# A change to a kernel

A Trainium2 kernel in Tile for eight cores. Each change is traced through the code before it is run; then its result is given, and at the end why.

## The inputs

From the reference program:

~~~python
kernel_name = 'mk_xattn_ffn_d2_seqx_r4_b75a77'
~~~

The reference program's inputs, by name, type and shape, before any split over the cores:

~~~text
x: bfloat16 [16, 256, 256]
ctx_1024: bfloat16 [16, 256, 256]
L0_ffn_gate_w: bfloat16 [256, 8]
L0_ffn_gate_b: bfloat16 [8]
L0_ffn_w1: bfloat16 [8, 256, 1024]
L0_ffn_b1: bfloat16 [8, 1024]
L0_ffn_w2: bfloat16 [8, 1024, 256]
L0_ffn_b2: bfloat16 [8, 256]
L1_xattn_w_q: bfloat16 [256, 256]
L1_xattn_w_kv: bfloat16 [512, 256]
L1_xattn_w_out: bfloat16 [256, 256]
L1_xattn_b_out: bfloat16 [256]
L1_ffn_w1: bfloat16 [1024, 256]
L1_ffn_b1: bfloat16 [1024]
L1_ffn_w2: bfloat16 [256, 1024]
L1_ffn_b2: bfloat16 [256]
~~~

## The kernel

This version passes the check below.

~~~python
import ml_dtypes
import numpy as np
from concourse import mybir
F32 = mybir.dt.float32
BF16 = mybir.dt.bfloat16
U32 = mybir.dt.uint32
F16 = mybir.dt.float16
ACTF = mybir.ActivationFunctionType
OP = mybir.AluOpType
AX = mybir.AxisListType
H, DK, D, E, FF, HID = 16, 16, 256, 8, 1024, 1024
EPS = 1e-5
def input_shard_spec():
    every = ("core_a", "core_b", "hbm")
    return {"x": (every, None, None), "ctx_1024": (every, None, None)}
def kernel(tc, ins, outs):
    nc = tc.nc
    V, S, G, T = nc.vector, nc.scalar, nc.gpsimd, nc.tensor
    out = outs[0]
    from contextlib import ExitStack
    with ExitStack() as stack, ExitStack() as stack2:
        cpool = stack.enter_context(tc.tile_pool(name="consts", bufs=1))
        wk = stack.enter_context(tc.tile_pool(name="work", bufs=2))
        ps = stack.enter_context(tc.psum_pool(name="psum", bufs=1))
        def const(shape, dt, name):
            return cpool.tile(shape, dt, name=name)
        xf = ins["x"][:, :, :].flatten_outer_dims()
        cf = ins["ctx_1024"][:, :, :].flatten_outer_dims()
        xsb = const([128, 4, D], BF16, "xsb")
        csb = const([128, 4, D], BF16, "csb")
        ctxT = const([128, 2, 512], BF16, "ctxT")
        wqT = const([128, 2, D], BF16, "wqT")
        wkvT = const([128, 2, 2 * D], BF16, "wkvT")
        woT = const([128, 2, D], BF16, "woT")
        w1fT = const([128, 2, HID], BF16, "w1fT")
        w2fT = const([128, 8, D], BF16, "w2fT")
        b1T = const([128, 1, 64], BF16, "b1T")
        par = (np.arange(128) // 16) % 2
        cst = np.concatenate([np.stack([1.0 - par, par], 1), np.tile(np.arange(8.0), (128, 1)),
                              np.full((128, 4), -0.5)], 1).astype(np.float32)
        cst_t = nc.inline_tensor(cst, name="c_misc")
        ident_t = nc.inline_tensor(np.eye(128).astype(ml_dtypes.bfloat16), name="c_ident")
        heads = np.arange(128) // 16
        same_t = nc.inline_tensor(np.concatenate([heads[:, None] == np.arange(8)[None], heads[:, None] == heads[None]],
                                                 1).astype(ml_dtypes.bfloat16), name="c_heads")
        same = const([128, 136], BF16, "same")
        cm = const([128, 14], F32, "cm")
        pmask, iota8, mhalf = cm[:, 0:2], cm[:, 2:10], cm[:, 10:14]
        identb = const([128, 128], BF16, "identb")
        gw = const([128, 2, E], BF16, "gw")
        gb = const([128, E], BF16, "gb")
        b2e = const([E, D], BF16, "b2e")
        bo = const([128, D], BF16, "bo")
        b2f = const([128, D], BF16, "b2f")
        b1f = const([128, HID], BF16, "b1f")
        w1_sb = [const([128, 2, FF], BF16, f"w1_{e}") for e in range(E)]
        w2_sb = [const([128, 8, D], BF16, f"w2_{e}") for e in range(E)]
        v0 = const([128, 4, H, 17], BF16, "v0")
        v1 = const([128, 4, H, 17], BF16, "v1")
        zero = const([128, 512], BF16, "zero")
        junk = const([128, 1], F32, "junk")
        low = const([128, 1], F32, "low")
        high = const([128, 1], F32, "high")
        ones = const([128, 128], BF16, "ones")
        ones8 = const([128, 128], BF16, "ones8")
        def load_expert(e):
            nc.sync.dma_start(out=w1_sb[e][:], in_=ins["L0_ffn_w1"][e, :, :].rearrange("(c p) f -> p c f", p=128))
            nc.sync.dma_start(out=w2_sb[e][:], in_=ins["L0_ffn_w2"][e, :, :].rearrange("(c p) d -> p c d", p=128))
        def load_rows(q, dst, src, hb):
            q.dma_start(out=dst[:, 2 * hb:2 * hb + 2, :],
                        in_=src[hb * 256:(hb + 1) * 256, :].rearrange("(b p) d -> p b d", p=128))
        G.memset(b1f[:], 0.0)
        load_rows(nc.sync, xsb, xf, 0)
        nc.sync.dma_start_transpose(out=ctxT[:], in_=cf)
        nc.scalar.dma_start(out=cm[:], in_=cst_t[:])
        nc.scalar.dma_start(out=identb[:], in_=ident_t[:])
        load_rows(nc.scalar, csb, cf, 0)
        load_rows(nc.scalar, xsb, xf, 1)
        load_rows(nc.scalar, csb, cf, 1)
        nc.sync.dma_start_transpose(out=wkvT[:], in_=ins["L1_xattn_w_kv"][:, :])
        nc.sync.dma_start_transpose(out=wqT[:], in_=ins["L1_xattn_w_q"][:, :])
        nc.sync.dma_start(out=gw[:], in_=ins["L0_ffn_gate_w"][:, :].rearrange("(c p) e -> p c e", p=128))
        nc.sync.dma_start(out=gb[:], in_=ins["L0_ffn_gate_b"][:].partition_broadcast(128))
        nc.sync.dma_start_transpose(out=b1T[:], in_=ins["L0_ffn_b1"][:, :].rearrange("e (c p) -> (e c) p", p=128))
        load_expert(0)
        load_expert(1)
        nc.sync.dma_start(out=same[:], in_=same_t[:])
        nc.sync.dma_start(out=b2e[:], in_=ins["L0_ffn_b2"][:, :])
        nc.sync.dma_start(out=bo[:], in_=ins["L1_xattn_b_out"][:].partition_broadcast(128))
        nc.sync.dma_start(out=b2f[:], in_=ins["L1_ffn_b2"][:].partition_broadcast(128))
        nc.sync.dma_start(out=b1f[0:1, :], in_=ins["L1_ffn_b1"][:].unsqueeze(0))
        for e in range(2, E):
            load_expert(e)
        nc.sync.dma_start_transpose(out=woT[:], in_=ins["L1_xattn_w_out"][:, :])
        nc.sync.dma_start_transpose(out=w1fT[:], in_=ins["L1_ffn_w1"][:, :])
        nc.sync.dma_start_transpose(out=w2fT[:], in_=ins["L1_ffn_w2"][:, :])
        x1 = const([128, 4, D], F32, "x1")
        acc = const([128, 4, D], F32, "acc")
        x3 = x1
        send = [const([128, D], BF16, f"send{i}") for i in range(4)]
        k1T = const([128, 2, 512], BF16, "k1T")
        w2q = const([128, 8, D], F16, "w2q")
        bqh = const([128, D], F16, "bqh")
        b1c = const([128, 64], F32, "b1c")
        def mm(shape, dt=F32):
            return ps.tile(shape, dt, name="mm", tag="mm", bufs=2)
        def ln_stats(src, nb, mv, i):
            if i == 0:
                mv.append(wk.tile([128, nb, 6], F32, name="st", tag="st"))
                mv.append(wk.tile([128, nb, 2], F32, name="mv", tag="mv"))
            V.bn_stats(out=mv[0][:, i, :], in_=src[:, i, :])
            V.bn_aggr(out=mv[1][:, i, :], in_=mv[0][:, i, :])
        def layernorm(src, nb, dst, scale=1.0, mv=None):
            if mv is None:
                mv = []
                for i in range(nb):
                    ln_stats(src, nb, mv, i)
            mv = mv[1]
            rs = wk.tile([128, nb], F32, name="rs", tag="rs")
            G.tensor_scalar(out=rs[:], in0=mv[:, :, 1], scalar1=EPS, scalar2=scale ** -2, op0=OP.add, op1=OP.mult)
            G.tensor_tensor(out=rs[:], in0=rs[:], in1=mhalf[:, :nb], op=OP.pow)
            for i in range(nb):
                V.tensor_scalar(out=dst[:, i, :], in0=src[:, i, :], scalar1=mv[:, i, 0:1], scalar2=rs[:, i:i + 1],
                                op0=OP.subtract, op1=OP.mult)
        def transposes(src, nb):
            t = mm([128, 1024], BF16)
            for c in range(2):
                for i in range(nb):
                    o = (c * nb + i) * 128
                    T.transpose(t[:, o:o + 128], src[:, i, c * 128:(c + 1) * 128], identb[:])
            return t[:, :2 * nb * 128].rearrange("p (c n) -> p c n", c=2)
        def masked(psrc, qm):
            for c in range(2):
                for k in range(2):
                    V.tensor_scalar(out=qm[c][:, k, :], in0=psrc[:, c, :], scalar1=pmask[:, k:k + 1],
                                    scalar2=None, op0=OP.mult)
        def warm(func):
            S.activation(out=junk[:], in_=pmask[:, 0:1], func=func)
        def qtiles(nq):
            return [wk.tile([128, 2, nq], BF16, name=f"qm{c}", tag=f"qm{c}", bufs=3) for c in range(2)]
        def quant43(src, dst, shape, how):
            u = wk.tile(shape, F32, name="fq_u", tag="fqu", bufs=3)
            s = wk.tile(shape, F32, name="fq_s", tag="fqs", bufs=3)
            if how == "w":
                V.scalar_tensor_tensor(out=u[:], in0=src, scalar=-1.0, in1=src, op0=OP.mult, op1=OP.max)
                V.tensor_scalar(out=u[:], in0=u[:], scalar1=2.0 ** -6, scalar2=2.0 ** 28, op0=OP.max, op1=OP.mult)
                V.scalar_tensor_tensor(out=s[:], in0=src, scalar=2.0 ** 8, in1=u[:], op0=OP.mult, op1=OP.add)
            else:
                if "a" in how:
                    S.activation(out=u[:], in_=src, func=ACTF.Relu, scale=2.0 ** 20, bias=low[:])
                    S.activation(out=u[:], in_=u[:], func=ACTF.Identity, bias=high[:])
                else:
                    V.tensor_scalar(out=u[:], in0=src, scalar1=2.0 ** 2, scalar2=2.0 ** 20, op0=OP.max, op1=OP.mult)
                V.scalar_tensor_tensor(out=s[:], in0=src, scalar=0.0, in1=u[:], op0=OP.max, op1=OP.add)
            (G if "p" in how else V).tensor_tensor(out=dst, in0=s[:], in1=u[:], op=OP.subtract)
        def attention(qm, kT, vaug, b0, nb, avs, busy=0):
            nq = nb * 128
            kc, vb = (b0 // 2) * 256, (b0 // 2) * 2
            units = [(c, rp, kb) for c in range(2) for rp in range(2) for kb in range(2)]
            exs = {}
            def qk(u):
                c, rp, kb = units[u]
                sc = ps.tile([128, 2, 512], F32, name="sc", tag="sc", bufs=2)
                for j in range(2):
                    r = (2 * rp + j) * 32
                    T.matmul(sc[:, j, :2 * nq], lhsT=kT[r:r + 32, c, kc + kb * 128:kc + kb * 128 + 128],
                             rhs=qm[c][r:r + 32, :, :], start=True, stop=True)
                ex = wk.tile([128, 2, 512], BF16, name="ex", tag="ex", bufs=3)
                S.activation(out=ex[:, :, :2 * nq], in_=sc[:, :, :2 * nq], func=ACTF.Exp, scale=0.25)
                exs[u] = ex
            def av(u):
                c, rp, kb = units[u]
                ex = exs.pop(u)
                if u == 0:
                    for i in range(nb):
                        avs.append(ps.tile([128, 512], F32, name=f"av{i}", tag="av", bufs=2)[:, :])
                for j in range(2):
                    for par in range(2):
                        h = c * 8 + (2 * rp + j) * 2 + par
                        for i in range(nb):
                            T.matmul(avs[i][:, h * 17:(h + 1) * 17],
                                     lhsT=ex[:, j, par * nq + i * 128:par * nq + (i + 1) * 128],
                                     rhs=vaug[:, vb + kb, h, :], start=(u == 0 and j == 0 and par == 0),
                                     stop=(u == 7 and j == 1 and par == 1), skip_group_check=True)
                for _ in range(busy):
                    T.matmul(avs[0][:, 272:512], lhsT=zero[:, 0:128], rhs=zero[:, 0:240], start=False, stop=False,
                             skip_group_check=True)
            return [(lambda u=u: qk(u), lambda u=u: av(u)) for u in range(8)]
        def safe_attention(qm, kT, vaug, b0, nb, avs, busy=0):
            kc, vb = (b0 // 2) * 256, (b0 // 2) * 2
            def head(h):
                c, r = h // 8, (h % 8) // 2 * 32
                if h == 0:
                    for i in range(nb):
                        avs.append(ps.tile([128, 512], F32, name=f"sav{i}", tag="av", bufs=2)[:, :])
                for i in range(nb):
                    sc = mm([128, 256])
                    T.matmul(sc[:], lhsT=qm[c][r:r + 32, h % 2, i * 128:(i + 1) * 128], rhs=kT[r:r + 32, c, kc:kc + 256],
                             start=True, stop=True)
                    nm = wk.tile([128, 1], F32, name="nm", tag="nm")
                    V.reduce_max(out=nm[:], in_=sc[:], axis=AX.X)
                    V.tensor_scalar(out=nm[:], in0=nm[:], scalar1=-0.25, scalar2=None, op0=OP.mult)
                    pr = wk.tile([128, 256], BF16, name="pr", tag="pr")
                    S.activation(out=pr[:], in_=sc[:], func=ACTF.Exp, scale=0.25, bias=nm[:])
                    t = ps.tile([128, 2, 128], BF16, name="spt", tag="sc", bufs=2)
                    for kb in range(2):
                        T.transpose(t[:, kb, :], pr[:, kb * 128:(kb + 1) * 128], identb[:])
                    pT = wk.tile([128, 2, 128], BF16, name="pT", tag="pT")
                    V.tensor_copy(out=pT[:], in_=t[:])
                    for kb in range(2):
                        T.matmul(avs[i][:, h * 17:(h + 1) * 17], lhsT=pT[:, kb, :], rhs=vaug[:, vb + kb, h, :],
                                 start=(h == 0 and kb == 0), stop=(h == H - 1 and kb == 1), skip_group_check=True)
            return [lambda h=h: head(h) for h in range(H)]
        def normalize(avs, dsts):
            rcs = []
            for av in avs:
                a = av[:, :H * 17].rearrange("p (h d) -> p h d", d=17)
                rcs.append(wk.tile([128, H, 1], F32, name="rc", tag="rc"))
                V.reciprocal(out=rcs[-1][:], in_=a[:, :, 16:17])
            for av, rc, dst in zip(avs, rcs, dsts):
                a = av[:, :H * 17].rearrange("p (h d) -> p h d", d=17)
                V.tensor_tensor(out=dst, in0=a[:, :, 0:16], in1=rc[:].to_broadcast([128, H, 16]), op=OP.mult)
        def attn0(g, attention=attention):
            b0, nb = 2 * g, 2
            xn = wk.tile([128, nb, D], BF16, name="xn", tag="xn")
            layernorm(xsb[:, b0:b0 + nb, :], nb, xn)
            qm = qtiles(nb * 128)
            avs = []
            def begin():
                masked(transposes(xn, nb), qm)
            def end():
                nrm = [wk.tile([128, H, 16], F32, name="nrm", tag="nrm") for _ in range(nb)]
                normalize(avs, [n[:] for n in nrm])
                for i in range(nb):
                    V.tensor_tensor(out=x1[:, b0 + i, :], in0=nrm[i][:].rearrange("p h d -> p (h d)"),
                                    in1=xsb[:, b0 + i, :], op=OP.add)
            return [begin], attention(qm, ctxT, v0, b0, nb, avs, 2 * g), [end]
        def prep_kv():
            def kstep(oc):
                p = ps.tile([128, 2, 512], F32, name="kp", tag="sc", bufs=2)[:, 0, :]
                for c in range(2):
                    T.matmul(p, lhsT=wkvT[:, c, oc * 128:(oc + 1) * 128], rhs=ctxT[:, c, :],
                             start=(c == 0), stop=(c == 1))
                S.activation(out=k1T[:, oc, :], in_=p, func=ACTF.Copy)
            def vstep(b):
                p = mm([128, D])
                for c in range(2):
                    T.matmul(p[:], lhsT=ctxT[:, c, b * 128:(b + 1) * 128], rhs=wkvT[:, c, D:],
                             start=(c == 0), stop=(c == 1))
                V.tensor_copy(out=v1[:, b, :, 0:16], in_=p[:].rearrange("p (h d) -> p h d", h=H))
            return [lambda: kstep(0), lambda: kstep(1)] + [lambda b=b: vstep(b) for b in range(4)]
        def prep_ffn():
            def wstep(k):
                quant43(w2fT[:, 2 * k:2 * k + 2, :], w2q[:, 2 * k:2 * k + 2, :], [128, 2, 256], "w")
            return [lambda k=k: wstep(k) for k in range(4)]
        def route(b0, nb):
            st = {}
            nq = nb * 128
            w = wk.tile([128, nb, E], F32, name="wr", tag="wr")
            xT = wk.tile([128, 2, nq], BF16, name="xT", tag="xT")
            def ln():
                xnf = wk.tile([128, nb, D], F32, name="xnf", tag="xnf", bufs=1)
                layernorm(x1[:, b0:b0 + nb, :], nb, xnf)
                st["hi"] = hi = wk.tile([128, nb, D], BF16, name="hi", tag="xn")
                st["lo"] = lo = wk.tile([128, nb, D], BF16, name="lo", tag="lo", bufs=1)
                V.tensor_copy(out=hi[:], in_=xnf[:])
                V.tensor_tensor(out=lo[:], in0=xnf[:], in1=hi[:], op=OP.subtract)
            def thi():
                V.tensor_copy(out=xT[:], in_=transposes(st["hi"], nb))
            def tlo():
                st["xTl"] = xTl = wk.tile([128, 2, nq], BF16, name="xTl", tag="xTl", bufs=1)
                V.tensor_copy(out=xTl[:], in_=transposes(st["lo"], nb))
            def logits():
                lgp = mm([128, nb, E])
                for i in range(nb):
                    k = 0
                    for src in (xT, st["xTl"]):
                        for c in range(2):
                            T.matmul(lgp[:, i, :], lhsT=src[:, c, i * 128:(i + 1) * 128], rhs=gw[:, c, :],
                                     start=(k == 0), stop=(k == 3))
                            k += 1
                lg = wk.tile([128, nb, E], F32, name="lg", tag="lg")
                V.tensor_tensor(out=lg[:], in0=lgp[:], in1=gb[:].unsqueeze(1).to_broadcast([128, nb, E]), op=OP.add)
                m1 = wk.tile([128, nb, 8], F32, name="m1", tag="m1")
                i1 = wk.tile([128, nb, 8], U32, name="i1", tag="i1")
                fi = wk.tile([128, nb, 2], F32, name="fi", tag="fi")
                oh = wk.tile([128, nb, E], F32, name="oh", tag="oh")
                for i in range(nb):
                    V.max(out=m1[:, i, :], in_=lg[:, i, :])
                    V.max_index(out=i1[:, i, :], in_max=m1[:, i, :], in_values=lg[:, i, :])
                V.tensor_copy(out=fi[:], in_=i1[:, :, 0:2])
                dd = wk.tile([128, nb], F32, name="dd", tag="dd")
                V.tensor_tensor(out=dd[:], in0=m1[:, :, 1], in1=m1[:, :, 0], op=OP.subtract)
                st["dd"], st["fi"], st["oh"] = dd, fi, oh
            def weights():
                dd, fi, oh = st["dd"], st["fi"], st["oh"]
                th = wk.tile([128, nb], F32, name="th", tag="th")
                S.activation(out=th[:], in_=dd[:], func=ACTF.Tanh, scale=0.5)
                w1c = wk.tile([128, nb], F32, name="w1c", tag="w1c")
                w2c = wk.tile([128, nb], F32, name="w2c", tag="w2c")
                V.tensor_scalar(out=w1c[:], in0=th[:], scalar1=-0.5, scalar2=0.5, op0=OP.mult, op1=OP.add)
                V.tensor_scalar(out=w2c[:], in0=th[:], scalar1=0.5, scalar2=0.5, op0=OP.mult, op1=OP.add)
                for i in range(nb):
                    V.tensor_scalar(out=oh[:, i, :], in0=iota8, scalar1=fi[:, i, 0:1], scalar2=w1c[:, i:i + 1],
                                    op0=OP.is_equal, op1=OP.mult)
                    V.tensor_scalar(out=w[:, i, :], in0=iota8, scalar1=fi[:, i, 1:2], scalar2=w2c[:, i:i + 1],
                                    op0=OP.is_equal, op1=OP.mult)
                V.tensor_tensor(out=w[:], in0=w[:], in1=oh[:], op=OP.add)
                st["wb"] = wb = wk.tile([128, nb, E], BF16, name="wb", tag="wb")
                V.tensor_copy(out=wb[:], in_=w[:])
            def bias():
                t = mm([128, 1024], BF16)
                for i in range(nb):
                    T.transpose(t[:E, i * 128:(i + 1) * 128], st["wb"][:, i, :], identb[:])
                st["wT"] = wT = wk.tile([E, nq], BF16, name="wT", tag="wT")
                V.tensor_copy(out=wT[:], in_=t[:E, :nq])
            def bias2():
                p = mm([128, nb, D])
                for i in range(nb):
                    T.matmul(p[:, i, :], lhsT=st["wT"][:, i * 128:(i + 1) * 128], rhs=b2e[:], start=True, stop=True)
                V.tensor_tensor(out=acc[:, b0:b0 + nb, :], in0=p[:], in1=acc[:, b0:b0 + nb, :], op=OP.add)
            return xT, w, [ln, thi, tlo, logits, weights], [bias, bias2]
        def moe(b0, nb, xT, w):
            nq = nb * 128
            hs = {}
            def stage1(e, t):
                if t == 0:
                    hs[e] = wk.tile([128, 8, nq], BF16, name="hT", tag="hT")
                p = ps.tile([128, 4, nq], F32, name="hp", tag="sc", bufs=2)
                for j in range(4):
                    fc = t * 4 + j
                    for c in range(2):
                        T.matmul(p[:, j, :], lhsT=w1_sb[e][:, c, fc * 128:(fc + 1) * 128], rhs=xT[:, c, :],
                                 start=(c == 0), stop=(c == 1))
                for j in range(4):
                    fc = t * 4 + j
                    S.activation(out=hs[e][:, fc, :], in_=p[:, j, :], func=ACTF.Gelu,
                                 bias=b1c[:, e * 8 + fc:e * 8 + fc + 1])
            def stage2(e, i):
                p = mm([128, D])
                for fc in range(8):
                    T.matmul(p[:], lhsT=hs[e][:, fc, i * 128:(i + 1) * 128], rhs=w2_sb[e][:, fc, :],
                             start=(fc == 0), stop=(fc == 7))
                V.scalar_tensor_tensor(out=acc[:, b0 + i, :], in0=p[:], scalar=w[:, i, e:e + 1],
                                       in1=(acc if e else x1)[:, b0 + i, :], op0=OP.mult, op1=OP.add)
            steps = []
            for e in range(E):
                for t in range(2):
                    steps.append(lambda e=e, t=t: stage1(e, t))
                    if e and (e < E - 1 or nb == 1):
                        if t < nb:
                            steps.append(lambda e=e, t=t: stage2(e - 1, t))
                    elif e and t:
                        steps.append(lambda e=e: stage2(e - 1, 0))
            steps.append(lambda: stage2(E - 1, 0))
            for e in (E - 2, E - 1):
                for i in range(1, nb):
                    steps.append(lambda e=e, i=i: stage2(e, i))
            return steps
        def attn1(b0, nb, attention=attention, busy=2):
            nq = nb * 128
            qm = qtiles(nq)
            st = {}
            avs = []
            def stats(i):
                ln_stats(acc[:, b0:b0 + nb, :], nb, st.setdefault("mv", []), i)
            def ln():
                st["xn"] = xn = wk.tile([128, nb, D], BF16, name="xn2", tag="xn2", bufs=2)
                layernorm(acc[:, b0:b0 + nb, :], nb, xn, 1.0, st["mv"])
                for i in range(nb):
                    G.tensor_tensor(out=acc[:, b0 + i, :], in0=acc[:, b0 + i, :], in1=bo[:], op=OP.add)
            def tr():
                st["xT"] = xT = wk.tile([128, 2, nq], BF16, name="x2T", tag="x2T", bufs=2)
                V.tensor_copy(out=xT[:], in_=transposes(st["xn"], nb))
            def q():
                p = mm([128, 2, nq])
                for oc in range(2):
                    for c in range(2):
                        T.matmul(p[:, oc, :], lhsT=wqT[:, c, oc * 128:(oc + 1) * 128], rhs=st["xT"][:, c, :],
                                 start=(c == 0), stop=(c == 1))
                masked(p[:], qm)
            def nrm():
                st["o"] = o = wk.tile([128, nb, D], BF16, name="o", tag="o")
                normalize(avs, [o[:, i, :].rearrange("p (h d) -> p h d", h=H) for i in range(nb)])
            def otr():
                st["oT"] = oT = wk.tile([128, 2, nq], BF16, name="oT", tag="oT", bufs=2)
                V.tensor_copy(out=oT[:], in_=transposes(st["o"], nb))
            def oproj():
                pp = mm([128, nb, D])
                for i in range(nb):
                    for c in range(2):
                        T.matmul(pp[:, i, :], lhsT=st["oT"][:, c, i * 128:(i + 1) * 128], rhs=woT[:, c, :],
                                 start=(c == 0), stop=(c == 1))
                V.tensor_tensor(out=x3[:, b0:b0 + nb, :], in0=pp[:], in1=acc[:, b0:b0 + nb, :], op=OP.add)
            return [lambda i=i: stats(i) for i in range(nb)] + [ln, tr, q], attention(qm, k1T, v1, b0, nb, avs, busy), [nrm, otr, oproj]
        def ffn1(b0, nb, how):
            nq = nb * 128
            st = {}
            def ln():
                st["xn"] = xn = wk.tile([128, nb, D], BF16, name="xn3", tag="xn3", bufs=2)
                layernorm(x3[:, b0:b0 + nb, :], nb, xn, 256.0)
            def tr():
                st["xT"] = xT = wk.tile([128, 2, nq], BF16, name="x3T", tag="x3T", bufs=3)
                if b0:
                    S.activation(out=xT[:], in_=transposes(st["xn"], nb), func=ACTF.Copy)
                else:
                    V.tensor_copy(out=xT[:], in_=transposes(st["xn"], nb))
            def up(i, t):
                if i == 0 and t == 0:
                    st["hq"] = wk.tile([128, 8, nq], F16, name="hq", tag="hq", bufs=2)
                tok = slice(i * 128, (i + 1) * 128)
                p = ps.tile([128, 2, 512], F32, name="up", tag="sc", bufs=2)[:, 0, :] if t == 0 else \
                    ps.tile([128, 512], F32, name="up", tag="av", bufs=2)[:, :]
                p = p.rearrange("p (j q) -> p j q", j=4)
                for j in range(4):
                    fc = 4 * t + j
                    for c in range(2):
                        T.matmul(p[:, j, :], lhsT=w1fT[:, c, fc * 128:(fc + 1) * 128], rhs=st["xT"][:, c, tok],
                                 start=(c == 0), stop=False)
                    T.matmul(p[:, j, :], lhsT=b1f[:, fc * 128:(fc + 1) * 128], rhs=ones8[:], start=False, stop=True)
                quant43(p, st["hq"][:, 4 * t:4 * t + 4, tok], [128, 4, 128], how[2 * i + t])
            def down(i):
                p = mm([128, D])
                for fc in range(8):
                    T.matmul(p[:], lhsT=st["hq"][:, fc, i * 128:(i + 1) * 128], rhs=w2q[:, fc, :],
                             start=(fc == 0), stop=(fc == 7))
                y = wk.tile([128, D], F16, name="y", tag="y")
                V.scalar_tensor_tensor(out=y[:], in0=p[:], scalar=2.0 ** -16, in1=bqh[:], op0=OP.mult, op1=OP.add)
                V.tensor_tensor(out=send[b0 + i][:], in0=y[:], in1=x3[:, b0 + i, :], op=OP.add)
            return [ln, tr], [lambda i=i, t=t: up(i, t) for i in range(nb) for t in range(2)], \
                [lambda i=i: down(i) for i in range(nb)]
        def run(steps):
            for f in steps:
                f()
        def idle(n, tag="mm"):
            p = ps.tile([128, 2, 512], F32, name="idle", tag="sc", bufs=2)[:, 0, :] if tag == "sc" else mm([128, 512])
            for _ in range(n):
                T.matmul(p[:, :256], lhsT=zero[:, 0:128], rhs=zero[:, 0:256], start=True, stop=True)
        def place(main, at, first=0):
            for k, f in enumerate(main):
                if k < first:
                    continue
                for h in at.pop(k, []):
                    h()
                f()
            for k in sorted(at):
                run(at[k])
        def pipe(units, ahead=2):
            steps = [u[0] for u in units[:ahead]]
            for k, u in enumerate(units):
                if k + ahead < len(units):
                    steps.append(units[k + ahead][0])
                steps.append(u[1])
            return steps
        gstat = const([128, 3], BF16, "gstat")
        gvf = const([128, 16], BF16, "gvf")
        gall = const([128, 8, 16], BF16, "gall")
        gint = const([128, 1], mybir.dt.int32, "gint")
        def guard():
            st = {}
            def squares(j):
                st[j] = sq = wk.tile([128, 1024], BF16, name="sq", tag="ex", bufs=3)
                k = (csb, k1T)[j][:].rearrange("p a b -> p (a b)")
                G.tensor_tensor(out=sq[:], in0=k, in1=k, op=OP.mult)
            def norms0():
                n = wk.tile([128, 64], F32, name="gn0", tag="gn0", bufs=1)
                V.reduce_sum(out=n[:], in_=st[0][:].rearrange("p (h d) -> p h d", d=16), axis=AX.X)
                V.reduce_max(out=gstat[:, 1:2], in_=n[:], axis=AX.X)
            def norms1(c):
                if c == 0:
                    st["n"] = wk.tile([8, 2], F32, name="gn", tag="gn", bufs=1)
                p = mm([8, 512])
                T.matmul(p[:], lhsT=same[:, 0:8], rhs=st[1][:, c * 512:(c + 1) * 512], start=True, stop=True)
                V.reduce_max(out=st["n"][:, c:c + 1], in_=p[:], axis=AX.X)
            def gram():
                p = mm([128, 2, 128])
                for oc in range(2):
                    for c in range(2):
                        T.matmul(p[:, oc, :], lhsT=wqT[:, c, oc * 128:(oc + 1) * 128],
                                 rhs=wqT[:, c, oc * 128:(oc + 1) * 128], start=(c == 0), stop=(c == 1))
                st["g"] = gm = wk.tile([128, 2, 128], BF16, name="gm", tag="gm", bufs=1)
                for oc in range(2):
                    V.tensor_tensor(out=gm[:, oc, :], in0=p[:, oc, :], in1=same[:, 8:136], op=OP.mult)
            def gram2():
                p = mm([128, 2, 128])
                for oc in range(2):
                    T.matmul(p[:, oc, :], lhsT=st["g"][:, oc, :], rhs=st["g"][:, oc, :], start=True, stop=True)
                ab = wk.tile([128, 2, 128], F32, name="gab", tag="gab", bufs=1)
                V.tensor_copy(out=ab[:], in_=p[:])
                V.scalar_tensor_tensor(out=ab[:], in0=ab[:], scalar=-1.0, in1=ab[:], op0=OP.mult, op1=OP.max)
                r = wk.tile([128, 2], F32, name="gr", tag="gr", bufs=1)
                V.reduce_sum(out=r[:], in_=ab[:], axis=AX.X)
                V.tensor_tensor(out=gstat[:, 0:1], in0=r[:, 0:1], in1=r[:, 1:2], op=OP.max)
            def rows():
                V.reduce_max(out=gstat[0:8, 2:3], in_=st["n"][:], axis=AX.X)
                p = mm([1, 3, 128])
                for j in range(3):
                    T.matmul(p[:, j, :], lhsT=gstat[:, j:j + 1], rhs=identb[:], start=True, stop=True)
                m = wk.tile([1, 3], F32, name="gm3", tag="gm3", bufs=1)
                V.reduce_max(out=m[:], in_=p[:], axis=AX.X)
                V.tensor_tensor(out=m[:, 0:1], in0=m[:, 0:1], in1=m[:, 2:3], op=OP.mult)
                V.tensor_tensor(out=m[:, 0:1], in0=m[:, 0:1], in1=m[:, 2:3], op=OP.mult)
                V.tensor_scalar(out=m[:, 0:1], in0=m[:, 0:1], scalar1=9e4, scalar2=None, op0=OP.is_le)
                V.tensor_scalar(out=m[:, 1:2], in0=m[:, 1:2], scalar1=300.0, scalar2=m[:, 0:1], op0=OP.is_le,
                                op1=OP.mult)
                st["v"] = v = wk.tile([1, 16], BF16, name="gv", tag="gv", bufs=1)
                V.tensor_scalar(out=v[:], in0=m[:, 1:2].to_broadcast([1, 16]), scalar1=-1.0, scalar2=1.0, op0=OP.mult,
                                op1=OP.add)
            def spread():
                p = mm([128, 16])
                T.matmul(p[:], lhsT=ones[0:1, 0:128], rhs=st["v"][:], start=True, stop=True)
                V.tensor_copy(out=gvf[:], in_=p[:])
                inc = cc.remote_dma_broadcast_einops(gall[:], gvf[:], remote_sem=cc.sems[4], repeat="R p f -> S p R f")
                cc.wait_inc(cc.sems[4], inc, acquire=[gall[:]])
            def flag():
                m = wk.tile([128, 1], F32, name="gf", tag="gf", bufs=1)
                V.reduce_max(out=m[:], in_=gall[:].rearrange("p r f -> p (r f)"), axis=AX.X)
                V.tensor_copy(out=gint[:], in_=m[:])
            return [lambda: squares(0), lambda: squares(1), norms0, gram, gram2, lambda: norms1(0), lambda: norms1(1), rows,
                    spread, flag]
        def redo():
            for g in range(2):
                a, m, e = attn0(g, safe_attention)
                run(a + m + e)
                xT, w, ra, rb = route(2 * g, 2)
                run(ra + moe(2 * g, 2, xT, w) + rb)
                a, m, e = attn1(2 * g, 2, safe_attention)
                run(a + m + e)
                a, u, d = ffn1(2 * g, 2, [""] * 4)
                run(a + u + d)
            with tc.collective(replica_groups=[list(range(8))], shared_outs=[e[:] for e in every], sems=4) as cc:
                for k in range(4):
                    gather(cc, k)
        every = [const([128, 8, D], BF16, f"every{b}") for b in range(4)]
        of = out[:, :, :].flatten_outer_dims().rearrange("(r b p) d -> p r b d", p=128, b=4)
        def gather(cc, b):
            inc = cc.remote_dma_broadcast_einops(every[b][:], send[b][:], remote_sem=cc.sems[b],
                                                 repeat="R p f -> S p R f")
            cc.wait_inc(cc.sems[b], inc, acquire=[every[b][:]])
            for h in range(2):
                q = nc.scalar if b == 3 and h else nc.sync
                q.dma_start(out=of[:, 4 * h:4 * h + 4, b], in_=every[b][:, 4 * h:4 * h + 4])
        def start():
            V.memset(zero[:], 0.0)
            V.memset(ones[:], 1.0)
            G.memset(ones8[:], 256.0)
            G.memset(low[:], -2.0 ** 22)
            G.memset(high[:], 2.0 ** 22)
            G.memset(gstat[:], 0.0)
            G.memset(v0[:, :, :, 16:17], 1.0)
            p = mm([128, 512])
            for _ in range(9):
                T.matmul(p[:], lhsT=zero[:, 0:128], rhs=zero[:], start=True, stop=True)
        def vcopy(g):
            c4 = csb[:, 2 * g:2 * g + 2, :].rearrange("p b (h d) -> p b h d", h=H)
            G.tensor_copy(out=v0[:, 2 * g:2 * g + 2, :, 0:16], in_=c4)
        with tc.manual_schedule(engines={mybir.EngineType.PE, mybir.EngineType.Activation,
                                         mybir.EngineType.Pool}):
            with tc.manual_schedule(engines={mybir.EngineType.DVE}):
                start()
                kv = prep_kv()
                a0b, a0m, a0e = attn0(0)
                vcopy(0)
                run(a0b)
                run(kv[:2])
                a1b, a1m, a1e = attn0(1)
                vcopy(1)
                G.tensor_copy(out=b1c[:], in_=b1T[:, 0, :])
                G.tensor_copy(out=bqh[:], in_=b2f[:])
                G.memset(v1[:, :, :, 16:17], 1.0)
                xT0, w0, r0a, r0b = route(0, 2)
                place(pipe(a0m + a1m), {
                    2: kv[2:4], 8: a1b, 18: a0e, 20: r0a[:1], 30: r0a[1:2]})
            warm(ACTF.Gelu)
            run(a1e)
            xT1, w1_, r1a, r1b = route(2, 2)
            pf = prep_ffn()
            gd = guard()
            m0 = moe(0, 2, xT0, w0)
            m1 = moe(2, 2, xT1, w1_)
            r0a[2]()
            idle(4, "sc")
            place(m0, {1: r0a[3:4], 2: r0a[4:], 5: r1a[:1], 7: r0b[:1], 8: r0b[1:], 9: r1a[1:2],
                       10: r1a[2:3], 11: r1a[3:4], 12: r1a[4:], 17: r1b[:1], 19: kv[4:5], 21: kv[5:],
                       13: gd[:1] + pf[:1], 16: pf[1:2], 18: gd[1:2] + pf[2:3], 20: pf[3:4], 22: gd[2:3], 25: gd[3:4],
                       28: gd[4:5]})
            q0b, q0m, q0e = attn1(0, 2)
            f0a, f0u, f0d = ffn1(0, 2, ["ap", "ap", "ap", "ap"])
            t1b, t1m, t1e = attn1(2, 2)
            f1a, f1u, f1d = ffn1(2, 2, ["", "ap", "ap", ""])
            run(q0b[:3])
            cc = stack2.enter_context(tc.collective(replica_groups=[list(range(8))], shared_outs=[e[:] for e in every + [gall]],
                                                    sems=5))
            m1[0]()
            n = len(m1) - 1
            units = pipe(q0m + t1m)
            place(m1[1:], {5: q0b[3:4], 7: q0b[4:5], 8: [r1b[1]], 11: gd[5:6], 14: gd[6:7], 17: gd[7:8], 22: gd[8:9],
                           n - 3: [lambda: warm(ACTF.Exp)] + units[:2], n - 2: t1b[:1]})
            run(t1b[1:3])
            place(units, {11: t1b[3:4], 13: t1b[4:5], 18: q0e[:1] + [lambda: idle(10)], 21: q0e[1:2],
                          23: q0e[2:3] + f0a[:1], 30: f0a[1:2]}, 2)
            t1e[0]()
            f0u[0]()
            t1e[1]()
            f0u[1]()
            t1e[2]()
            f1a[0]()
            run(f0u[2:])
            f0d[0]()
            gather(cc, 0)
            f1a[1]()
            idle(6)
            run(f1u[:2])
            f0d[1]()
            gather(cc, 1)
            run(f1u[2:])
            idle(2)
            f1d[0]()
            gather(cc, 2)
            idle(2)
            f1d[1]()
            gather(cc, 3)
            stack2.close()
            gd[9]()
        with tc.If(nc.values_load(gint[0:1, 0:1], min_val=0, max_val=1)):
            redo()
~~~

## The check

Each version is built for the chip and then run in the instruction-level simulator with its race detector on. The run must end, and the outputs must be finite and agree with the reference within bounds. A version can fail by a data race, a semaphore race, a deadlock, NaN or inf, wrong values, a read of memory that it has not written, or a refusal by the build. The simulator fills memory that was never written with NaN and refuses most reads of bytes that still belong to an earlier tile. Tile gives a tile its slot at its first write; tiles of one tag take their slots in the order in which the code first writes them, while other ready work may be reordered; a deadlock over slots is found when the kernel is built.

## Change 1, to the kernel above

~~~diff
--- before.py
+++ after.py
@@ -234,7 +234,7 @@
                 for i in range(nb):
                     V.tensor_tensor(out=x1[:, b0 + i, :], in0=nrm[i][:].rearrange("p h d -> p (h d)"),
                                     in1=xsb[:, b0 + i, :], op=OP.add)
-            return [begin], attention(qm, ctxT, v0, b0, nb, avs, 2 * g), [end]
+            return [begin], attention(qm, ctxT, v0, b0, nb, avs, 1), [end]
         def prep_kv():
             def kstep(oc):
                 p = ps.tile([128, 2, 512], F32, name="kp", tag="sc", bufs=2)[:, 0, :]
@@ -456,10 +456,11 @@
         gvf = const([128, 16], BF16, "gvf")
         gall = const([128, 8, 16], BF16, "gall")
         gint = const([128, 1], mybir.dt.int32, "gint")
-        def guard():
+        def guard(after):
             st = {}
             def squares(j):
                 st[j] = sq = wk.tile([128, 1024], BF16, name="sq", tag="ex", bufs=3)
+                G.tensor_copy(out=sq[:, 0:8], in_=after[:, 0, :])
                 k = (csb, k1T)[j][:].rearrange("p a b -> p (a b)")
                 G.tensor_tensor(out=sq[:], in0=k, in1=k, op=OP.mult)
             def norms0():
@@ -570,17 +571,16 @@
                 G.memset(v1[:, :, :, 16:17], 1.0)
                 xT0, w0, r0a, r0b = route(0, 2)
                 place(pipe(a0m + a1m), {
-                    2: kv[2:4], 8: a1b, 18: a0e, 20: r0a[:1], 30: r0a[1:2]})
+                    2: kv[2:4], 8: a1b, 18: a0e, 20: r0a[:1], 26: r0a[1:3], 30: r0a[3:4]})
             warm(ACTF.Gelu)
+            r0a[4]()
             run(a1e)
             xT1, w1_, r1a, r1b = route(2, 2)
             pf = prep_ffn()
-            gd = guard()
+            gd = guard(w1_)
             m0 = moe(0, 2, xT0, w0)
             m1 = moe(2, 2, xT1, w1_)
-            r0a[2]()
-            idle(4, "sc")
-            place(m0, {1: r0a[3:4], 2: r0a[4:], 5: r1a[:1], 7: r0b[:1], 8: r0b[1:], 9: r1a[1:2],
+            place(m0, {4: r0b[:1], 5: r1a[:1], 8: r0b[1:], 9: r1a[1:2],
                        10: r1a[2:3], 11: r1a[3:4], 12: r1a[4:], 17: r1b[:1], 19: kv[4:5], 21: kv[5:],
                        13: gd[:1] + pf[:1], 16: pf[1:2], 18: gd[1:2] + pf[2:3], 20: pf[3:4], 22: gd[2:3], 25: gd[3:4],
                        28: gd[4:5]})
~~~

### Trace

1. The diff, in order.
 - `attn0` passes `busy` 1 instead of `2 * g`. This touches tag "av" columns 272:512 and `zero`.
 - `guard(after)` with `G.tensor_copy(out=sq[:, 0:8], in_=after[:, 0, :])` adds a Pool write of tag "ex" and a Pool read of tag "wr".
 - The first `place` runs `r0a[1:3]` at 26 and `r0a[3:4]` at 30, touching tags "mm", "xT", "xTl", "lg", "m1", "i1", "fi", "dd".
 - `r0a[4]()` now follows `warm(ACTF.Gelu)`, touching "th", "w1c", "w2c", "oh", "wr", "wb".
 - `guard(w1_)` supplies the new argument.
 - The separate `r0a[2]()` and `idle(4, "sc")` go. `r0b[:1]` moves from 7 to 4, and the entries at 1 and 2 vanish.

2. Busy matmuls. Each unit of both groups now issues one `T.matmul(avs[0][:, 272:512], lhsT=zero[:, 0:128], rhs=zero[:, 0:240], start=False, ...)`. Group 0 formerly had none and group 1 had two. Does group 0 read an unwritten `zero`, or disturb its sums? `V.memset(zero[:], 0.0)` is the first line of `start()`, ahead of all attention. Heads occupy h*17 for h = 0..15, so columns 0..271; 272..511 is disjoint and ends with the 512-element bank. In unit 0 the `start=True` matmul (j=0, par=0) of `avs[0]` comes before the busy one. The Trainium skill's PSUM page says a matmul without the first flag overwrites where the bit is clear and adds where it is set, so these columns receive zero on the first trip and zero again later, and no bits of columns 0..271 are cleared. `normalize` reads `av[:, :H * 17]` only. In unit 7 the busy matmul follows the last `stop=True`; the read in `end` comes later in code on the same bank and is tracked as a dependency. `safe_attention` accepts `busy` and ignores it. No fault here.

3. Step indices of the first `place`. `pipe(a0m + a1m)` has 16 units: steps 0 and 1 are qk0, qk1; step 2+2k is qk(k+2) and 3+2k is av k for k up to 13; step 28 is qk15, 29 av13, 30 av14, 31 av15. av7 is step 17. Helpers run before their index, so `a0e` at 18 follows av7, `r0a[0]` at 20 follows it, 26 is before qk14, and 30 is before av14. Both keys are below 32 and are popped in order.

4. Producers for `thi`, `tlo`, `logits`. `ln` at 20 writes `st["hi"]` and `st["lo"]` from `x1[:, 0:2]`, which `a0e` wrote at 18. `thi` writes `xT`, `tlo` writes `xTl`, and `logits` at 30 reads `xT`, `st["xTl"]`, `gw`, `gb`. The dictionary keys exist when the Python runs, and the two DMAs for `gw` and `gb` are issued near the kernel's head. No read precedes its writer.

5. With DVE now in manual order for `tlo` and `logits`, can PE and DVE block each other? "mm" has two slots. Tiles ahead of `thi` are the warm-up tile, group 0's transposes, two `vstep` tiles and group 1's transposes, each consumed by DVE lines placed before step 20. Then `thi` takes one slot and `tlo` the next. `lgp` takes the slot freed by `V.tensor_copy(out=xT[:], ...)`, a DVE line ahead of it. PE waits at the logits matmul for the `xTl` copy, which waits for transposes earlier on PE. Every edge points backward in code, so there is no cycle.

6. Could the other engines close a loop at that point? The DVE chain in `logits` needs only `lgp` and `gb`. PE goes on to av14, which needs an `ex` tile from ACT; its exp needs qk14, ahead of it on PE. The "av" slots for group 1 need `a0e`'s `normalize`, placed at 18 on DVE, and av8 is step 19. Pool's `rs` lines for `ln` follow the vcopies and the two bias copies, whose sources are DMAs. This closes as well.

7. Slots of single-buffer tags. "lo", "xTl" and "xnf" have one buffer. Route 0's `xnf` dies in `ln`, `lo` at the `tlo` transposes, and `xTl` at the logits matmuls. Route 1's first writes are at 5 (`ln`) and 10 (`tlo`) of `m0`, after those deaths. "xn" is written in the order xn0, xn1, hi0, hi1 with two slots; hi0 needs xn0 dead, which step 0's transposes gave, and hi1 needs xn1 dead, at step 8. These hold.

8. `r0a[4]()` after `warm(ACTF.Gelu)`. It reads `dd`, `fi`, `oh` from `st`, set by `logits` at 30. ACT runs the junk Gelu, then Tanh on `dd`, then later Gelus. Does ACT at Tanh wait for something behind it on ACT? `dd` comes from DVE work that needs exps already issued at most. `oh` is allocated in `logits` but first written in `weights`, before `w + oh`. `run(a1e)` then uses "rc" and "nrm", none of them held by `weights`.

9. `m0`'s order. Indices: 0 s1(0,0), 1 s1(0,1), 2 s1(1,0), 3 s2(0,0), 4 s1(1,1), 5 s2(0,1), 6 s1(2,0), 7 s2(1,0), 8 s1(2,1). s2(0,0) needs `w` of route 0, written by `weights` before the loop. `bias` at 4 transposes `st["wb"]`, also written, and writes `wT`. `bias2` at 8 adds to `acc[:, 0:2]`; both blocks were first written by s2(0,0) at 3 and s2(0,1) at 5. `acc` is therefore never read unwritten.

10. The removed `idle(4, "sc")` allocated one "sc" tile, wrote it and fed no reader. s1(0,0) takes the next "sc" slot instead, after its exp reader. No reader waited on the idle result; PE activity and the "sc" slot order change.

11. New Pool copy. `after` is `w1_`, [128, 2, 8] F32 in SBUF; `after[:, 0, :]` is [128, 8] and matches `sq[:, 0:8]` in BF16 in SBUF. The PSUM ban on GpSimd is not involved. Is `w1_` written at the first copy? `r1a[4:]` runs at 12 and ends with `V.tensor_tensor(out=w[:], ...)`; `gd[:1]` runs at 13 and `gd[1:2]` at 18. `w1_` stays live until `m1`'s last stage 2, and "wr" holds two tiles, `w0` and `w1_`, with no third before `redo`. The name `w1_` is bound by `route(2, 2)` just above.

12. Does the copied value survive? `G.tensor_tensor(out=sq[:], in0=k, in1=k, op=OP.mult)` follows on Pool and covers all 1024 columns: `csb` is 4*256, `k1T` 2*512. The two writes overlap on the same partitions, so each Q7 core rewrites only its own share, and the write-after-write is tracked. The norms thus see pure squares, and the guard's flag is unchanged.

13. Can Pool's wait on `w1_` stall into a cycle? Route 1's `weights` needs its `ln`, whose Pool lines were issued at 5, ahead of 13. Its other inputs are PE, DVE and ACT lines placed before 13. The next Pool work is the second `squares` and then `attn1`'s `layernorm`, neither feeding route 1. For "ex" there are three slots: the tail exps die at av15, the two `sq` tiles die at `norms0` and `norms1(1)`, and `attn1`'s first `ex` is at n-3 of `m1`, after 14. With DVE free here, its order still follows these dependencies.

14. Weighing. No semaphore count, collective or output DMA changes, and the arithmetic is the same apart from zeros in spare columns. The riskiest new access is Pool's read of `w1_` ahead of the squares; `12: r1a[4:]` before `13: gd[:1]` closes it, and the full-width square closes the stray write. The logits moved into the DVE-ordered block form only backward edges. The forecast is that the version passes.

Verdict before the run: it passes the check (chance of passing: 93 in 100).

### Result

The version passed the check.

## Why change 1 passed

A near version read memory that it had not written, or went out of bounds:

~~~text
concourse.bass_interp.WorkerFailure: Worker process crashed during simulation: 1 (exit code 1), 2 (exit code 1), 3 (exit code 1), 4 (exit code 1), 5 (exit code 1), 6 (exit code 1), 7 (exit code 1), 8 (exit code 1)
Worker 1 raised RuntimeError: Attempt to read data for sbuf tensor acc_183 (id: 49) accessed memory that's partially uninitialized
(The other workers' errors are in this exception's `raised`, and on stderr.)
~~~

From that version to this one:

~~~diff
--- before.py
+++ after.py
@@ -581,5 +581,5 @@
             m0 = moe(0, 2, xT0, w0)
             m1 = moe(2, 2, xT1, w1_)
-            place(m0, {3: r0b[:1], 4: r0b[1:], 5: r1a[:1], 9: r1a[1:2],
+            place(m0, {4: r0b[:1], 5: r1a[:1], 8: r0b[1:], 9: r1a[1:2],
                        10: r1a[2:3], 11: r1a[3:4], 12: r1a[4:], 17: r1b[:1], 19: kv[4:5], 21: kv[5:],
                        13: gd[:1] + pf[:1], 16: pf[1:2], 18: gd[1:2] + pf[2:3], 20: pf[3:4], 22: gd[2:3], 25: gd[3:4],
~~~

The tightest spot is `bias2`, which reads `acc[:, b0:b0 + nb, :]` and adds to it. In route 0 that is blocks 0 and 1, and `acc` has no other initialiser: its first writes there are the expert-0 `stage2` calls, which take `x1` as `in1` through `(acc if e else x1)`.

With nb = 2, the steps of `m0` are stage1(0,0), stage1(0,1), stage1(1,0), stage2(0,0), stage1(1,1), stage2(0,1), so blocks 0 and 1 are written at indices 3 and 5. `place` runs a helper before the step of its key.

The near version's `4: r0b[1:]` put `bias2` after index 3 but before index 5, with block 1 of `acc` never written. That fits its message, "sbuf tensor acc_183 ... partially uninitialized"; the message does not name the reading instruction, but of the two helpers whose keys differ only `bias2` reads `acc`, in this `tensor_tensor`.

Here `8: r0b[1:]` comes after both writes, and `4: r0b[:1]` only transposes `wb`, already written by `r0a[4]()`, into `wT`. The code's step order decides this, together with the check's rule against reading unwritten memory. Tile adds waits on earlier writers; it cannot wait for a write that comes later in the code.

On a chip. No chip run of this version is shown, and a pass in the simulator leaves that open.

The trace in hindsight. The forecast was right, and step 9 decided it: it counted the two first writes of `acc` at 3 and 5 against `bias2` at 8.

Step 5 is false in "each consumed by DVE lines": the warm-up tile `p = mm([128, 512])` in `start()` has no reader, so only PE's own matmuls touch it.

Step 7 is false in "which step 0's transposes gave": `xn0` is transposed in `run(a0b)`, before the first `place`; index 0 there is qk0.

Step 11 is false in "ends with `V.tensor_tensor(out=w[:], ...)`": that line is the last write of `w`, but `weights` ends with `V.tensor_copy(out=wb[:], in_=w[:])`.

None of these changes the result. The pass settles the slot doubts of steps 5 to 8 and the Pool read of steps 11 to 13 for the build and the simulator only. Step 14 named that Pool read as riskiest; the near run points to `acc`.

To carry over. When a helper that reads and adds to an accumulator is moved in an interleaved step list, count the index of the first write of every block it reads, and check that its key comes after the last of them.
